# A change to a kernel

A Trainium2 kernel in raw Bass. Each change is traced through the code before it is run; then its result is given, and at the end why.

## The kernel

This version passes the check below. Parts that the changes do not touch are left out, as marked.

~~~python
import numpy as np
import concourse.bass as bass
from concourse import mybir
F32 = mybir.dt.float32
BF16 = mybir.dt.bfloat16
I32 = mybir.dt.int32
ALU = mybir.AluOpType
ACT = mybir.ActivationFunctionType
AX = mybir.AxisListType
P = 128
NODES, FEAT = 6250, 128
EDGES = 206250
HEADS0, HEADS1 = 4, 8
EDGE_DIM = 16
GROUP = 8
CHUNK_GROUPS = 12
CHUNK_TILES = GROUP * CHUNK_GROUPS
# ... lines 18 to 20 left out
TILES = -(-EDGES // P)
CHUNKS = -(-TILES // CHUNK_TILES)
TILES0 = CHUNKS * CHUNK_TILES
GROUPS0 = TILES0 // GROUP
GROUPS1 = -(-TILES // GROUP)
# ... lines 26 to 28 left out
NODE_ROWS = NODE_BLOCKS * P
MROW = FEAT + HEADS0
XROW = MROW + HEADS0
PARTS = 3
WIN = 42
KWIN = PARTS * WIN
# ... lines 35 to 38 left out
RING_COLS = 2 * CHUNK_TILES * XROW
# ... lines 40 to 47 left out
def counter(eng, name):
    reg = eng.alloc_register(name)
    eng.reg_mov(reg, 0)
    return reg
def window_starts(eng, regs, base_row, first_group, pass_no):
    eng.reg_load(regs, base_row[0:1, bass.DynSlice(first_group, len(regs))])
    out = []
    for reg in regs:
        eng.reg_add(reg, reg, pass_no * WIN)
        eng.reg_alu(reg, reg, NODES, op=ALU.min)
        out.append(eng.snap(reg, min_val=0, max_val=NODES))
    return out
# ... lines 60 to 63 left out
    return eng.snap(reg, min_val=0, max_val=NODE_ROWS - FIN_NODES)
def wait_here(eng, sem, value, gate):
    eng.wait_ge(sem, value)
    eng.sem_inc(gate, 1)
def program(nc, xT, xpad, src_idx0, src_tile, dst_tile, dst_row, dst_runs, base_rep, last_rep, base_row,
            ea_turned, ea, ew, w_linT, w_lin, att, w_edge, att_edge, wqkvT, rows, fin_row, ident, iota, node_of, own_tile, sel, sel_heads, fold,
            out):
    S = nc.alloc_semaphore
    def sb(name, shape, dt=F32):
        return nc.alloc_sbuf_tensor(name, shape, dt).ap()
    x_table = nc.dram_tensor("x_table", [NODE_ROWS, XROW], F32, kind="Internal").ap()
    ai_table = nc.dram_tensor("ai_table", [NODE_ROWS, PARTS, HEADS0], BF16, kind="Internal").ap()
    q_table = nc.dram_tensor("q_table", [NODE_ROWS, PARTS, FEAT], BF16, kind="Internal").ap()
    x1_table = nc.dram_tensor("x1_table", [NODE_ROWS, FEAT], F32, kind="Internal").ap()
    kv_table = nc.dram_tensor("kv_table", [NODE_ROWS, 2 * FEAT], F32, kind="Internal").ap()
# ... lines 79 to 83 left out
    drel = sb("drel", [P, TILES0])
    base_sb = sb("base_sb", [1, GROUPS0], I32)
    passes_sb = sb("passes_sb", [P, 1], I32)
    fin_sb = sb("fin_sb", [1, CHUNKS], I32)
    rows_sb = sb("rows_sb", [P, 3 * FEAT])
    w_sb = sb("w_sb", [P, 3 * FEAT])
    sumT = sb("sumT", [P, NODE_ROWS])
    den_cols = sb("den_cols", [P, NODE_ROWS])
    denT = den_cols[0:HEADS0, :]
    idx1 = den_cols[:, 0:GROUPS1 * GROUP].bitcast(I32)
    we_att = sb("we_att", [P, GROUP * HEADS0])
    base_f = sb("base_f", [P, GROUPS0])
    node_col = sb("node_col", [P, 1])
    node_pass = sb("node_pass", [P, 1])
    ring = sb("ring", [P, RING_COLS])
    work = sb("work", [P, 5 * GROUP * P])
# ... lines 100 to 106 stand in the diff
    bank = [psum[:, i * 512:(i + 1) * 512] for i in range(8)]
    wide = [psum[:, (4 + 2 * i) * 512:(6 + 2 * i) * 512] for i in range(2)]
    dst_i = ring[:, 0:TILES0].bitcast(I32)
    base_i = ring[:, TILES0:TILES0 + GROUPS0].bitcast(I32)
    last_i = ring[:, TILES0 + GROUPS0:TILES0 + 2 * GROUPS0].bitcast(I32)
    span_i = ring[:, TILES0 + 2 * GROUPS0:TILES0 + 3 * GROUPS0].bitcast(I32)
    fin_i = ring[:, TILES0 + 3 * GROUPS0:TILES0 + 3 * GROUPS0 + CHUNKS + 1].bitcast(I32)
    fin_span = ring[:, TILES0 + 3 * GROUPS0 + 32:TILES0 + 3 * GROUPS0 + 32 + CHUNKS].bitcast(I32)
    fin_passes = ring[:, TILES0 + 3 * GROUPS0 + 60:TILES0 + 3 * GROUPS0 + 61].bitcast(I32)
    at = TILES0 + 3 * GROUPS0 + 64
    att_sb = ring[:, at:at + 2 * HEADS0]
    w_lin_sb = ring[:, at + 16:at + 16 + FEAT]
    w_edge_sb = ring[:, at + 160:at + 160 + P]
    att_edge_sb = ring[:, at + 288:at + 288 + HEADS0]
# ... lines 121 to 148 left out
    PIECE_PAIRS = 5
# ... lines 150 to 157 left out
    def prepare_sync(sp):
        sp.dma_start(idx0[0], src_idx0[0, :, :]).then_inc(first_idx_in, 16)
# ... lines 160 to 162 left out
        for i, (first, past) in enumerate(LOADS):
# ... lines 164 to 166 left out
        with sp.Fori(0, PIECES) as i:
            sp.wait_ge(rows_copied, PIECE_PAIRS * (i + 2))
            sp.dma_start(x_table[bass.DynSlice(i * PIECE_NODES, PIECE_NODES), :].rearrange("(b p) w -> p b w", p=P),
                         table_rows[:, bass.DynSlice(i * 2 * PIECE_PAIRS, 2 * PIECE_PAIRS), :]).then_inc(rows_out, 16)
# ... lines 171 to 179 left out
    def prepare_tensor(pe):
        pe.wait_ge(weights_in, 96)
        pe.matmul(bank[0][:, 0:2 * HEADS0], w_lin_sb, att_sb, start=True, stop=True)
        pe.matmul(bank[1][:, 0:HEADS0], w_edge_sb, att_edge_sb, start=True, stop=True).then_inc(folded, 1)
# ... lines 184 to 192 left out
        for load, (first, past) in enumerate(LOADS):
# ... lines 194 to 196 left out
    def prepare_scalar(act):
# ... lines 198 to 202 left out
        for i in range(PIECES):
            for j in range(PIECE_PAIRS):
                act.wait_ge(rows_made, PIECE_PAIRS * i + j + 1)
                pair = table_rows[:, (i * PIECE_PAIRS + j) * 2:(i * PIECE_PAIRS + j) * 2 + 2, :]
                made = pair_ps[j].rearrange("p (b w) -> p b w", b=2)
                act.activation(pair[:, :, 0:FEAT], made[:, :, 0:FEAT], ACT.Copy)
                act.activation(pair[:, :, MROW:XROW], made[:, :, FEAT:FEAT + HEADS0], ACT.Copy).then_inc(rows_copied, 1)
    def prepare_vector(dve):
# ... lines 211 to 215 left out
        dve.tensor_copy(rhs0[:, FEAT:W0], bank[0][:, 0:2 * HEADS0]).then_inc(folded_sb, 1)
# ... lines 217 to 228 left out
        for part in range(1, PARTS):
# ... lines 230 to 256 left out
        dve.tensor_tensor(out=fin_span, in0=fin_i[:, 1:CHUNKS + 1], in1=fin_i[:, 0:CHUNKS], op=ALU.subtract)
        dve.drain()
        dve.tensor_reduce(out=fin_passes, in_=fin_span, axis=AX.X, op=ALU.max)
        dve.drain()
        dve.tensor_scalar(fin_passes, fin_passes, FIN_NODES - 1, None, ALU.add)
        dve.drain()
        dve.tensor_scalar(fin_passes, fin_passes, 9, None, ALU.arith_shift_right)
        dve.drain()
        dve.tensor_tensor(out=passes_sb, in0=passes_sb, in1=fin_passes, op=ALU.max).then_inc(prologue_over, 1)
    shared = dict(
        x_table=x_table, ai_table=ai_table, q_table=q_table, kv_table=kv_table, xpad=xpad,
        ai_out=ai_out, src_idx0=src_idx0, src_tile=src_tile, dst_row=dst_row, dst_runs=dst_runs, ea_turned=ea_turned,
        ea=ea, ew=ew, x1_table=x1_table, fin_sb=fin_sb, rows_sb=rows_sb, w_sb=w_sb, out=out, ident_sb=ident_sb, iota_sb=iota_sb,
# ... lines 270 to 276 stand in the diff
        @block.sync
        def _(eng):
            prepare_sync(eng)
            first[0](eng)
            second[0](eng)
        @block.gpsimd
        def _(eng):
            prepare_gpsimd(eng)
            first[1](eng)
            second[1](eng)
        @block.tensor
        def _(eng):
# ... lines 289 to 292 left out
        def _(eng):
# ... lines 294 to 297 left out
        def _(eng):
# ... lines 299 to 301 left out
def layer0(nc, S, sb, shared):
    k = shared
    GP = GROUP * P
    cut = [0]
    def part(cols):
        cut[0] += cols
        return k["work"][:, cut[0] - cols:cut[0]]
    onehot = [part(GROUP * WIN).rearrange("p (t n) -> p t n", t=GROUP) for _ in range(2)]
    message = [part(GROUP * MROW).rearrange("p (t f) -> p t f", t=GROUP) for _ in range(2)]
    sum_rows = [part(MROW)[0:WIN, :] for _ in range(2)]
    onehotT = [part(GP // 2).bitcast(BF16)[0:KWIN, :] for _ in range(2)]
# ... lines 313 to 336 left out
    q_ps, kv_ps = k["bank"][0], [k["bank"][4], k["bank"][5]]
# ... lines 338 to 357 left out
    dst_all = k["dst_all"]
    ea_pair = [sb(f"ea_pair{i}", [P, 2, P]) for i in range(2)]
    idx = k["idx0"]
# ... lines 361 to 364 left out
    iota_pass = k["bank"][3][:, 0:WIN]
    node_at = [k["bank"][3][0:KWIN, 64 + u:65 + u] for u in range(2)]
# ... lines 367 to 369 left out
    ahead, back = k["ahead"], k["back"]
# ... lines 371 to 381 left out
    sum_ps = [k["bank"][1 + u][:, 0:WIN] for u in range(2)]
    den_ps = [k["bank"][1 + u][0:HEADS0, P:P + WIN] for u in range(2)]
    idx_in = k["idx0_in"]
# ... lines 385 to 390 left out
    dst_in = [S(f"dst_in{i}") for i in range(2)]
    dst_used = S("dst_used")
    onehotT_made = S("onehotT_made")
# ... lines 394 to 396 left out
    msg_made = S("msg_made")
    rows_summed = S("rows_summed")
    sum_rows_copied = S("sum_rows_copied")
    summed = S("summed")
# ... lines 401 to 411 left out
    sp_gate = S("sp_gate")
    pe_gate = S("pe_gate")
# ... lines 414 to 417 left out
    pool_gate = S("pool_gate")
    dve_gate = S("dve_gate")
    act_gate = S("act_gate")
# ... lines 421 to 426 left out
    def on_sync(sp):
        wait_here(sp, k["prologue_over"], 1, sp_gate)
        passes = sp.value_load(k["passes_sb"][0:1, 0:1], min_val=1, max_val=MAX_PASSES)
        visit = counter(sp, "sp_visit0")
        regs = [sp.alloc_register(f"sp_base0{u}") for u in range(2)]
        fin_visit = counter(sp, "sp_fin_visit")
        fin_reg = sp.alloc_register("sp_fin")
        def finish(s):
            with sp.Fori(0, passes) as r:
                v = sp.snap(fin_visit)
                start = rows_start(sp, fin_reg, k["fin_sb"], s, r)
                sp.wait_ge(x_fin_used, v + 1)
                sp.dma_start(blocks(x_fin), k["xpad"][bass.DynSlice(start, FIN_NODES), :]
                             .rearrange("(b p) f -> p b f", p=P)).then_inc(x_fin_in, 16)
                sp.reg_add(fin_visit, fin_visit, 1)
        def chunk(s):
            sp.wait_ge(runs_used, s + 1)
            sp.dma_start(runs_dst, k["dst_runs"][bass.DynSlice(s, 1), :, :].rearrange("o p n -> (o p) n"))\
              .then_inc(runs_in, 16)
            with sp.Fori(0, passes) as r:
                with sp.Fori(0, HALF // 2) as i:
                    for e in range(2):
                        v = sp.snap(visit)
                        first_group = s * CHUNK_GROUPS + 4 * i + 2 * e
                        sp.wait_ge(ea_used, v + 1)
                        sp.dma_start(ea_pair[e], k["ea_turned"][bass.DynSlice(first_group, 2), :, :]
                                     .rearrange("g p e -> p g e")).then_inc(ea_in[e], 16)
                        starts = window_starts(sp, regs, k["base_sb"], first_group, r)
                        for u in range(2):
                            sp.wait_ge(dst_used, 2 * v + u + 1)
                            sp.dma_start(dst_all[u], k["dst_row"][0:1, bass.DynSlice((first_group + u) * GP, GP)]
                                         .to_broadcast([P, GP])).then_inc(dst_in[u], 16)
                            sp.wait_ge(scores_added, 2 * v + u + 1)
                            sp.dma_start(ai_win[:, bass.DynSlice((4 * i + 2 * e + u) * (ROWS + HEADS0), HEADS0)],
                                         k["ai_table"][bass.DynSlice(starts[u], WIN), :, :].rearrange("n s h -> (n s) h"))\
                              .then_inc(ai_in[u], 16)
                        sp.reg_add(visit, visit, 1)
# ... lines 464 to 470 left out
    def on_gpsimd(pool):
        ALL = 16 * CHUNK_TILES
        RAW = 16 * RAW_TILES
        def follow(t, s):
            if t < 16:
                wait_here(pool, dve_to_pe, STEPS * s - STEPS + (2 if t == 8 else 4), pool_gate)
            elif t == 16:
                wait_here(pool, shifted, s, pool_gate)
            elif t == 20:
                wait_here(pool, msg_made, s * CHUNK_GROUPS - CHUNK_GROUPS + 1, pool_gate)
            elif t < 72:
                wait_here(pool, sum_rows_copied, s * CHUNK_GROUPS - CHUNK_GROUPS + (t - 20) // 4, pool_gate)
            elif t == 72:
                wait_here(pool, fin_turned, s, pool_gate)
            elif t == 92:
                wait_here(pool, q_part_copied, s + 1, pool_gate)
        def chunk(h, nth, s, tiles, before, following, first=False):
            if not first:
                wait_here(pool, idx_in[h], 16 * (nth if h == 0 else nth + 1), pool_gate)
                wait_here(pool, rows_released, s + 1, pool_gate)
            for t in range(RAW_TILES if first else 0, tiles):
                if t >= 8 and t % 4 == 0 and not first:
                    follow(t, s)
                pool.indirect_dma_start(x_rows[:, h * CHUNK_TILES + t, :], None, k["x_table"],
                                        bass.IndirectOffsetOnAxis(idx[h][:, t:t + 1], 0))\
                    .then_inc(gathered[h], 16)
                if t == (RAW_TILES if first else 4):
                    if before is not None:
                        pool.wait_ge(gathered[1 - h], before)
                        pool.sem_inc(chunk_ready, 1)
                    if following is not None:
                        pool.dma_start(idx[1 - h], k["src_idx0"][bass.DynSlice(following, 1), :, :]
                                       .rearrange("o p n -> (o p) n")).then_inc(idx_in[1 - h], 16)
                    else:
                        pool.dma_start(idx[1 - h], k["src_tile"][:, 0:CHUNK_TILES]).then_inc(idx_in[1 - h], 16)
        chunk(0, 0, 0, CHUNK_TILES, None, 1, True)
        PAIRS = CHUNKS // 2 - 1
# ... lines 508 to 512 left out
        pool.wait_ge(gathered[0], ALL * (PAIRS + 1) + 16 * LAST_TILES - RAW)
        pool.sem_inc(chunk_ready, 1)
        pool.wait_ge(idx_in[1], 16 * (PAIRS + 2))
        wait_here(pool, k["prologue_over"], 1, pool_gate)
# ... lines 517 to 521 left out
    def on_tensor(pe):
# ... lines 523 to 525 left out
        fin_visit = counter(pe, "pe_fin_visit")
# ... lines 527 to 624 left out
        def finish():
            with pe.Fori(0, passes) as r:
                v = pe.snap(fin_visit)
                turn_slot(v)
                query()
                for half in range(2):
                    key_values(half)
                pe.reg_add(fin_visit, fin_visit, 1)
# ... lines 633 to 670 left out
    def on_scalar(act):
# ... lines 672 to 702 left out
        fin_visit = counter(act, "act_fin_visit")
# ... lines 704 to 737 left out
        def finish(s):
            with act.Fori(0, passes) as r:
                finish_slot(s, r)
# ... lines 741 to 751 left out
    def on_vector(dve):
# ... lines 753 to 755 left out
        fin_visit = counter(dve, "dve_fin_visit")
        c_visit = counter(dve, "dve_c_visit0")
        regs = [dve.alloc_register(f"dve_base0{u}") for u in range(2)]
        last_regs = [dve.alloc_register(f"dve_last0{u}") for u in range(LAST_GROUPS)]
        before = dve.alloc_register("dve_base_before0")
# ... lines 761 to 766 left out
        for credit, n in ((rows_released, 2), (ea_used, 2), (dst_used, 2), (scores_added, 2), (runs_used, 1),
                          (summed, 2), (x_fin_used, 1), (fin_written, 1), (q_part_copied, 1)):
# ... lines 769 to 771 left out
            dve.tensor_copy(k["node_pass"], k["node_col"])
# ... lines 773 to 779 left out
        def scores_onehot(u, v, group):
            dve.tensor_scalar(node_at[u], k["node_pass"][0:KWIN, :], k["base_f"][0:KWIN, bass.DynSlice(group, 1)],
                              None, ALU.add)
# ... lines 783 to 785 left out
            dve.tensor_tensor(out=onehotT[u], in0=dst_all[u][0:KWIN, :], in1=node_at[u].to_broadcast([KWIN, GP]),
                              op=ALU.is_equal).then_inc(onehotT_made, 1)
# ... lines 788 to 804 left out
        def maxima(s):
# ... lines 806 to 814 left out
            dve.tensor_tensor_scan(ahead, edge_change[:, 0:RUN], runs_ps, NEG, ALU.add, ALU.max).then_inc(dve_to_pe, 1)
# ... lines 816 to 840 left out
            dve.tensor_tensor_scan(*scan_back, NEG, ALU.add, ALU.max).then_inc(dve_to_pe, 1)
# ... lines 842 to 858 left out
            first = dve.snap(regs[0], min_val=0, max_val=NODES)
# ... lines 860 to 865 left out
        def make(u, s, tile):
            dve.tensor_tensor(out=onehot[u], in0=iota_pass.unsqueeze(1).to_broadcast([P, GROUP, WIN]),
                              in1=k["drel"][:, bass.DynSlice(s * CHUNK_TILES + tile, GROUP)].unsqueeze(2)
                              .to_broadcast([P, GROUP, WIN]), op=ALU.is_equal)
            dve.tensor_tensor(
# ... lines 871 to 875 left out
                op=ALU.mult).then_inc(msg_made, 1)
        def add(u, start, group):
            dve.wait_ge(summed, group + 3)
            for sums, part in ((k["sumT"], sum_ps[u]), (k["denT"], den_ps[u])):
                window = sums[:, bass.DynSlice(start, WIN)]
                last = dve.tensor_tensor(out=window, in0=window, in1=part, op=ALU.add)
            last.then_inc(sums_added, 1)
        def roots(nth, times, by_pool):
# ... lines 884 to 886 left out
            dve.tensor_scalar(rstd[nth], mv[nth][:, :, 1], LN_EPS, None, ALU.add).then_inc(var_made, 1)
            wait_here(dve, root_made, times, dve_gate)
        def finish(s, by_pool=False):
# ... lines 890 to 892 left out
            with dve.Fori(0, passes) as r:
# ... lines 894 to 917 left out
                dve.tensor_tensor(out=z, in0=z, in1=beta, op=ALU.add).then_inc(affine_made, 1)
# ... lines 919 to 937 left out
        def messages(s):
            wait_here(dve, fin_written, dve.snap(fin_visit) + 1, dve_gate)
            first_pass()
            with dve.Fori(0, passes) as r:
                def pair(g, first):
                    v = dve.snap(c_visit)
                    d = dve.snap(d_visit)
                    tile = 2 * g * GROUP
                    make(0, s, tile)
                    scores_onehot(0, d, (s + 1) * CHUNK_GROUPS + 2 * g)
                    if not first:
                        add(1, dve.snap(before, min_val=0, max_val=NODES), 2 * v - 1)
                    make(1, s, tile + GROUP)
                    scores_onehot(1, d, (s + 1) * CHUNK_GROUPS + 2 * g + 1)
                    starts = window_starts(dve, regs, k["base_sb"], s * CHUNK_GROUPS + 2 * g, r)
                    dve.reg_mov(before, starts[1])
                    add(0, starts[0], 2 * v)
                    dve.reg_add(c_visit, c_visit, 1)
                    dve.reg_add(d_visit, d_visit, 1)
# ... lines 957 to 963 left out
        def last_messages(s):
            wait_here(dve, fin_written, dve.snap(fin_visit) + 1, dve_gate)
            first_pass()
            with dve.Fori(0, passes) as r:
                done = 2 * dve.snap(c_visit)
                for g in range(LAST_GROUPS + 2):
                    if 2 <= g < LAST_GROUPS:
                        wait_here(dve, rows_summed, done + g - 1, dve_gate)
# ... lines 972 to 1000 left out
    shared.update(kv_out=kv_out, first_over=first_over)
    return on_sync, on_gpsimd, on_tensor, on_scalar, on_vector
def spread(dve, y, stats, mv, count):
    for b in range(count):
        dve.bn_stats(stats[:, b, :], y[:, b, :])
    dve.drain()
    for b in range(count):
        dve.bn_aggr(mv[:, b, :], stats[:, b, :])
    dve.drain()
def inverse_root(dve, root, var, scratch):
# ... lines 1011 to 1013 left out
    dve.tensor_scalar(less_half, var, LN_EPS, -0.5, ALU.add, ALU.mult)
    dve.drain()
    dve.tensor_scalar(root.bitcast(I32), root.bitcast(I32), 1, None, ALU.arith_shift_right)
    dve.drain()
    dve.tensor_scalar(root.bitcast(I32), root.bitcast(I32), -1, ROOT_MAGIC, ALU.mult, ALU.add)
    for _ in range(3):
        dve.drain()
        dve.tensor_tensor(out=t, in0=root, in1=root, op=ALU.mult)
        dve.drain()
        dve.tensor_tensor(out=t, in0=t, in1=less_half, op=ALU.mult)
        dve.drain()
        dve.scalar_tensor_tensor(out=root, in0=t, scalar=1.5, in1=root, op0=ALU.add, op1=ALU.mult)
    dve.drain()
# ... lines 1027 to 1047 stand in the diff
    stats = part(6 * FIN).rearrange("p (b w) -> p b w", b=FIN)
    mv = part(2 * FIN).rearrange("p (b w) -> p b w", b=FIN)
# ... lines 1050 to 1074 stand in the diff
    root_made = S("root1_made")
    rows_made = S("rows1_made")
    written = S("written")
    pe_gate = S("pe1_gate")
    act_gate = S("act1_gate")
# ... lines 1080 to 1168 stand in the diff
                wait_here(pe, rows_made, v + 1, pe_gate)
                wait_here(pe, sums_copied, v + 1, pe_gate)
                for b in range(FIN):
# ... lines 1172 to 1204 stand in the diff
            act.sem_inc(credit, n)
        def finish(s, due):
            with act.Fori(0, passes) as r:
                v = act.snap(fin_visit)
                start = rows_start(act, fin_reg, k["fin_sb"], s, r)
# ... lines 1210 to 1216 stand in the diff
                act.wait_ge(root_made, v + 1)
                for b in range(FIN):
                    last = act.activation(o[:, b * FEAT:(b + 1) * FEAT], y_ps[:, b * FEAT:(b + 1) * FEAT], ACT.Identity,
                                          bias=shift[:, b:b + 1], scale=rstd[:, b:b + 1])
                last.then_inc(rows_made, 1)
                act.drain()
                act.dma_start(rows_of(k["out"]), blocks(o)).then_inc(written, 16)
# ... lines 1224 to 1239 stand in the diff
        dve.tensor_copy(iota_pass, k["iota_sb"])
# ... lines 1241 to 1285 stand in the diff
                wait_here(dve, x1_in, 16 * (v + 1), dve_gate)
                wait_here(dve, fin_turned, v + 2, dve_gate)
                dve.tensor_tensor(out=y_ps, in0=y_ps, in1=x1_fin, op=ALU.add).then_inc(x1_used, 1)
                dve.drain()
                spread(dve, blocks(y_ps), stats, mv, FIN)
                inverse_root(dve, rstd, mv[:, :, 1], newton)
# ... lines 1292 to 1337 stand in the diff
           L0_gnn_att_src, L0_gnn_att_dst, L0_gnn_att_edge, L0_gnn_bias, L0_gnn_ln_gamma, L0_gnn_ln_beta,
           L1_gnn_Wq, L1_gnn_Wk, L1_gnn_Wv):
    import concourse.bacc as bacc
    from concourse.bass_utils import run_bass_kernel_spmd
    f32, i32 = np.float32, np.int32
    x = np.asarray(x)
# ... lines 1344 to 1346 left out
    dst_p = np.concatenate([dst, np.full(slots - EDGES, NODES, i32)])
    slots1 = GROUPS1 * GROUP * P
    ea = np.concatenate([np.asarray(edge_attr_128), np.zeros((slots1 - EDGES, FEAT), f32)])
# ... lines 1350 to 1400 left out
~~~

## The check

Each version is built for the chip and then run in the instruction-level simulator with its race detector on. The run must end, and the outputs must be finite and agree with the reference within bounds. A version can fail by a data race, a semaphore race, a deadlock, NaN or inf, wrong values, a read of memory that it has not written, or a refusal by the build. The simulator fills memory that was never written with NaN and refuses most reads of bytes that still belong to an earlier tile. The race detector takes semaphore waits and drains, with what follows from them, as order. Queue order serves between TensorE's matmuls and transposes, except in the row-tile case below; on another engine it does not order a compute instruction's write after an earlier compute instruction's read, whatever the distance. It also counts as data races, when nothing orders them, two engines on one PSUM bank and 32-partition quadrant, reads included; two matmuls from different row tiles of one tiling mode into one bank and quadrant; and two Pool instructions in which different Q7 cores both read or both write the same 16 partitions, the cores being counted from each operand's start partition. A wait on an engine's compute instruction covers its earlier compute instructions. Most reads of SBUF or PSUM bytes last written under another tensor's name are refused, padding included.

## Change 1, to the kernel above

~~~diff
--- before.py
+++ after.py
@@ -100,7 +100,8 @@
     score = sb("score", [P, HEADS0, CHUNK_TILES])
     ahead = sb("ahead", [P, RUN])
     back = sb("back", [P, RUN])
-    dst_all = [sb(f"dst_all{i}", [P, GROUP * P], I32) for i in range(2)]
+    dst_pair = sb("dst_pair", [P, 2 * GROUP * P], I32)
+    dst_all = [dst_pair[:, i * GROUP * P:(i + 1) * GROUP * P] for i in range(2)]
     idx0 = [sb(f"idx{i}", [P, CHUNK_TILES], I32) for i in range(2)]
     idx0_in = [S(f"idx_in{i}") for i in range(2)]
     psum = nc.alloc_psum_tensor("psum", [P, 8 * 512], F32).ap()
@@ -270,7 +271,7 @@
         node_col=node_col, node_pass=node_pass, sel_sb=sel_sb, sel_heads_sb=sel_heads_sb, fold_sb=fold_sb,
         drel=drel, base_f=base_f, base_sb=base_sb, passes_sb=passes_sb, sumT=sumT, denT=denT,
         rhs0=rhs0, raw_rows=raw_rows, raw_in=raw_in, prologue_over=prologue_over, ahead=ahead, back=back, score=score,
-        we_att=we_att, ring=ring, idx0=idx0, idx0_in=idx0_in, idx1=idx1, work=work, dst_all=dst_all, psum=psum, bank=bank, wide=wide)
+        we_att=we_att, ring=ring, idx0=idx0, idx0_in=idx0_in, idx1=idx1, work=work, dst_all=dst_all, dst_pair=dst_pair, psum=psum, bank=bank, wide=wide)
     first = layer0(nc, S, sb, shared)
     second = layer1(nc, S, sb, shared)
     with nc.Block() as block:
@@ -1027,21 +1028,28 @@
 def layer1(nc, S, sb, shared):
     k = shared
     GP = GROUP * P
-    SLOTS = 4
+    PAIR_TILES = 2 * GROUP
+    BUFS = 3
+    PAIRS = GROUPS1 // 2
+    CHUNK_PAIRS = CHUNK_GROUPS // 2
+    TAIL_PAIRS = PAIRS - CHUNK_PAIRS * (CHUNKS - 1)
+    LAST_PAIR_TILES = TILES - (PAIRS - 1) * PAIR_TILES
+    LAST_BUF = (PAIRS - 1) % BUFS
+    assert PAIRS * 2 == GROUPS1 and CHUNK_PAIRS % (2 * BUFS) == 0 and 2 < TAIL_PAIRS <= CHUNK_PAIRS
     cut = [0]
     def part(cols):
         cut[0] += cols
         return k["ring"][:, cut[0] - cols:cut[0]]
-    tiles3 = lambda t: t.rearrange("p (t n) -> p t n", t=GROUP)
-    kv = [tiles3(part(2 * GP)) for _ in range(SLOTS)]
-    w = [tiles3(part(GP)) for _ in range(SLOTS)]
-    q_win = [part(FEAT // 2).bitcast(BF16)[0:KWIN, :] for _ in range(SLOTS)]
-    prod = tiles3(part(GP))
+    tiles3 = lambda t: t.rearrange("p (t n) -> p t n", t=PAIR_TILES)
+    kv = [tiles3(part(4 * GP)) for _ in range(BUFS)]
+    w = [part(2 * GP) for _ in range(2)]
+    q_win = [[part(FEAT // 2).bitcast(BF16)[0:KWIN, :] for _ in range(2)] for _ in range(2)]
+    prod = part(2 * GP)
+    message = [tiles3(part(2 * GP)) for _ in range(2)]
     iota_pass = k["bank"][1][:, 0:WIN]
-    message = [tiles3(part(GP)) for _ in range(2)]
+    node_at = k["bank"][1][0:KWIN, 64:66]
+    alpha = k["bank"][1][:, P:P + PAIR_TILES * HEADS1]
     idx = k["idx1"]
-    alpha = k["bank"][1][:, P:P + GROUP * HEADS1]
-    node_at = [k["bank"][1][0:KWIN, 64 + u:65 + u] for u in range(2)]
     edge_w = part(GROUPS1 * GROUP)
     blocks = lambda t: t.rearrange("p (b f) -> p b f", b=FIN)
     x1_fin, sT, o = (part(FIN_NODES) for _ in range(3))
@@ -1050,25 +1058,30 @@
     rstd, shift, newton = part(FIN), part(FIN), part(2 * FIN)
     assert cut[0] <= RING_COLS
     y_ps = k["bank"][0][:, 0:FIN_NODES]
-    GW = GROUP * WIN
-    onehot = [tiles3(k["work"][:, u * GW:(u + 1) * GW]) for u in range(SLOTS)]
-    onehotT = [k["work"][:, SLOTS * GW + u * GP // 2:SLOTS * GW + (u + 1) * GP // 2].bitcast(BF16)[0:KWIN, :] for u in range(2)]
-    dst_all = k["dst_all"]
-    sum_ps = [k["wide"][0][:, u * 512:u * 512 + WIN] for u in range(2)]
-    q_ps = [k["psum"][:, 2 * 512:4 * 512], k["wide"][1]]
+    GW = PAIR_TILES * WIN
+    onehot = [tiles3(k["work"][:, u * GW:(u + 1) * GW]) for u in range(2)]
+    onehotT = k["work"][:, 2 * GW:2 * GW + GP].bitcast(BF16)[0:KWIN, :]
+    assert 2 * GW + GP <= 5 * GP
+    dst_pair = k["dst_pair"]
+    sum_ps = [k["bank"][4 + u][:, 0:WIN] for u in range(2)]
+    q_ps = [k["psum"][:, 2 * 512:4 * 512], k["psum"][:, 6 * 512:8 * 512]]
+    q_both = k["psum"].rearrange("p (u c) -> p u c", u=2)[:, :, GP:2 * GP]
+    by_group = lambda t: t.rearrange("p (u c) -> p u c", u=2)
     edge_w_in = S("edge_w_in")
     idx_in = S("idx1_in")
     x1_in = S("x1_in")
-    kv_in = [S(f"kv_in{i}") for i in range(SLOTS)]
+    kv_in = [S(f"kv_in{i}") for i in range(BUFS)]
     last_kv_in = S("last_kv_in")
-    w_in = [S(f"w1_in{i}") for i in range(SLOTS)]
-    q_in = [S(f"q_in{i}") for i in range(SLOTS)]
-    dst_in = [S(f"dst1_in{i}") for i in range(2)]
+    w_in = [S(f"w1_in{i}") for i in range(2)]
+    q_in = [S(f"q_in{i}") for i in range(2)]
+    dst_in = S("dst1_in")
     onehotT_made = S("onehot1T_made")
     q_spread = S("q_spread")
+    q_used = S("q_used")
     msg_made = S("msg1_made")
     summed = S("summed1")
     added = S("added1")
+    base_moved = S("base_moved")
     x1_used = S("x1_used")
     sums_copied = S("sums1_copied")
     fin_turned = S("fin1_turned")
@@ -1080,89 +1093,81 @@
     dve_gate = S("dve1_gate")
     pool_gate = S("pool1_gate")
     sp_gate = S("sp1_gate")
-    ROUNDS = -(-GROUPS1 // SLOTS)
-    LAST_ROUND = GROUPS1 - (ROUNDS - 1) * SLOTS
-    LAST_GROUP_TILES = TILES - (GROUPS1 - 1) * GROUP
-    CHUNK_ROUNDS = CHUNK_GROUPS // SLOTS
-    TAIL_ROUNDS = ROUNDS - 1 - CHUNK_ROUNDS * (CHUNKS - 1)
-    assert LAST_ROUND == 2 and CHUNK_ROUNDS * SLOTS == CHUNK_GROUPS and TAIL_ROUNDS == 2
-    def counters(eng, name):
-        return [counter(eng, f"{name}_{what}1") for what in ("groups", "rounds", "full_rounds")]
-    def values(eng, counts):
-        groups, rounds, full = (eng.snap(reg) for reg in counts)
-        return groups, [rounds if j < LAST_ROUND else full for j in range(SLOTS)]
-    def count_round(eng, counts, groups):
-        eng.reg_add(counts[0], counts[0], groups)
-        eng.reg_add(counts[1], counts[1], 1)
-        if groups == SLOTS:
-            eng.reg_add(counts[2], counts[2], 1)
+    MSG_CREDIT = BUFS
     def on_sync(sp):
         passes = sp.value_load(k["passes_sb"][0:1, 0:1], min_val=1, max_val=MAX_PASSES)
-        counts = counters(sp, "sp")
-        regs = [sp.alloc_register(f"sp_base1{u}") for u in range(SLOTS)]
-        def one_round(i, groups, r):
-            n0, _ = values(sp, counts)
-            starts = window_starts(sp, regs, k["base_sb"], SLOTS * i, r)
-            for j in range(groups):
-                sp.wait_ge(onehotT_made, n0 + j + 1)
-                sp.dma_start(dst_all[j % 2], k["dst_row"][0:1, bass.DynSlice((SLOTS * i + j) * GP, GP)]
-                             .to_broadcast([P, GP])).then_inc(dst_in[j % 2], 16)
-                sp.wait_ge(msg_made, n0 + j + 1)
-                sp.dma_start(q_win[j], k["q_table"][bass.DynSlice(starts[j], WIN), :, :].rearrange("n s f -> (n s) f"))\
-                  .then_inc(q_in[j], 16)
-                sp.dma_start(w[j].rearrange("p t f -> p (t f)"), k["ea"][bass.DynSlice(SLOTS * i + j, 1), :, :]
-                             .rearrange("o p n -> (o p) n")).then_inc(w_in[j], 16)
-            count_round(sp, counts, groups)
-        wait_here(sp, msg_made, SLOTS, sp_gate)
+        due = counter(sp, "sp_due1")
+        sp.reg_add(due, due, 1)
+        regs = [sp.alloc_register(f"sp_base1{u}") for u in range(CHUNK_GROUPS)]
+        def chunk(c, pairs):
+            sp.reg_load(regs[:2 * pairs], k["base_sb"][0:1, bass.DynSlice(CHUNK_GROUPS * c, 2 * pairs)])
+            for i in range(pairs):
+                e = i % 2
+                first_group = CHUNK_GROUPS * c + 2 * i
+                turn = sp.snap(due)
+                sp.wait_ge(onehotT_made, turn)
+                sp.dma_start(dst_pair, k["dst_row"][0:1, bass.DynSlice(first_group * GP, 2 * GP)]
+                             .to_broadcast([P, 2 * GP])).then_inc(dst_in, 16)
+                sp.wait_ge(q_spread, turn)
+                for u in range(2):
+                    start = sp.snap(regs[2 * i + u], min_val=0, max_val=NODES)
+                    sp.dma_start(q_win[e][u], k["q_table"][bass.DynSlice(start, WIN), :, :].rearrange("n s f -> (n s) f"))\
+                      .then_inc(q_in[e], 16)
+                sp.wait_ge(q_used, turn)
+                sp.dma_start(by_group(w[e]), k["ea"][bass.DynSlice(first_group, 2), :, :].rearrange("g p n -> p g n"))\
+                  .then_inc(w_in[e], 16)
+                sp.reg_add(due, due, 1)
+        wait_here(sp, msg_made, MSG_CREDIT, sp_gate)
         sp.dma_start(idx, k["src_tile"]).then_inc(idx_in, 16)
         sp.wait_ge(k["first_over"], 1)
         with sp.Fori(0, passes) as r:
-            wait_here(sp, msg_made, values(sp, counts)[0] + SLOTS, sp_gate)
-            with sp.Fori(0, ROUNDS - 1) as i:
-                one_round(i, SLOTS, r)
-            one_round(ROUNDS - 1, LAST_ROUND, r)
+            wait_here(sp, msg_made, sp.snap(due) + (MSG_CREDIT - 1), sp_gate)
+            wait_here(sp, base_moved, r + 1, sp_gate)
+            with sp.Fori(0, CHUNKS - 1) as c:
+                chunk(c, CHUNK_PAIRS)
+            chunk(CHUNKS - 1, TAIL_PAIRS)
     def on_gpsimd(pool):
         passes = pool.value_load(k["passes_sb"][0:1, 0:1], min_val=1, max_val=MAX_PASSES)
-        counts = counters(pool, "pool")
-        SUMS_DUE = 6
-        def one_round(i):
-            n0 = values(pool, counts)[0]
-            groups = SLOTS if i < ROUNDS - 1 else LAST_ROUND
-            for j in range(groups):
-                wait_here(pool, msg_made, n0 + j + 1, pool_gate)
-                for t in range(GROUP):
-                    if t == SUMS_DUE:
-                        wait_here(pool, summed, n0 + j + 1, pool_gate)
-                    tile = (SLOTS * i + j) * GROUP + t
-                    if tile >= TILES:
-                        continue
-                    if tile == CHUNK_TILES:
-                        pool.wait_ge(idx_in, 16)
-                    index = k["idx0"][1] if tile < CHUNK_TILES else idx
-                    pool.indirect_dma_start(kv[j][:, t, :], None, k["kv_table"],
-                                            bass.IndirectOffsetOnAxis(index[:, tile:tile + 1], 0))\
-                        .then_inc(last_kv_in if SLOTS * i + j == GROUPS1 - 1 else kv_in[j], 16)
-            count_round(pool, counts, groups)
+        done = counter(pool, "pool_pairs1")
+        SUMS_DUE = 12
+        def pair(p):
+            n = pool.snap(done)
+            wait_here(pool, msg_made, n + p + MSG_CREDIT - BUFS + 1, pool_gate)
+            for t in range(PAIR_TILES):
+                if t == SUMS_DUE:
+                    wait_here(pool, summed, n + p + 2, pool_gate)
+                tile = p * PAIR_TILES + t
+                if tile >= TILES:
+                    continue
+                if tile == CHUNK_TILES:
+                    pool.wait_ge(idx_in, 16)
+                index = k["idx0"][1] if tile < CHUNK_TILES else idx
+                pool.indirect_dma_start(kv[p % BUFS][:, t, :], None, k["kv_table"],
+                                        bass.IndirectOffsetOnAxis(index[:, tile:tile + 1], 0))\
+                    .then_inc(last_kv_in if p == PAIRS - 1 else kv_in[p % BUFS], 16)
         wait_here(pool, k["kv_out"], passes * (16 * CHUNKS), pool_gate)
         with pool.Fori(0, passes) as r:
-            wait_here(pool, msg_made, values(pool, counts)[0] + SLOTS, pool_gate)
-            for i in range(ROUNDS):
-                one_round(i)
+            wait_here(pool, msg_made, pool.snap(done) + MSG_CREDIT, pool_gate)
+            for p in range(PAIRS):
+                pair(p)
+            pool.reg_add(done, done, PAIRS)
     def on_tensor(pe):
         passes = pe.value_load(k["passes_sb"][0:1, 0:1], min_val=1, max_val=MAX_PASSES)
-        counts = counters(pe, "pe")
-        def spread(j):
-            for t in range(GROUP):
-                last = pe.matmul(q_ps[j % 2][:, t * P:(t + 1) * P], onehotT[j % 2][:, t * P:(t + 1) * P], q_win[j],
-                                 start=True, stop=True)
+        done = counter(pe, "pe_pairs1")
+        fin_visit = counter(pe, "pe_fin_visit1")
+        def spread(e):
+            for u in range(2):
+                for t in range(GROUP):
+                    last = pe.matmul(q_ps[u][:, t * P:(t + 1) * P], onehotT[:, u * GP + t * P:u * GP + (t + 1) * P], q_win[e][u],
+                                     start=True, stop=True)
             last.then_inc(q_spread, 1)
-        def sums(n, j):
-            pe.wait_ge(msg_made, n + SLOTS + 1)
-            for t in range(GROUP):
-                last = pe.matmul(sum_ps[j % 2], message[j % 2][:, t, :], onehot[j][:, t, :],
-                                 start=t == 0, stop=t == GROUP - 1)
+        def sums(n, e):
+            pe.wait_ge(msg_made, n + MSG_CREDIT + 1)
+            for u in range(2):
+                for t in range(GROUP):
+                    last = pe.matmul(sum_ps[u], message[e][:, u * GROUP + t, :], onehot[e][:, u * GROUP + t, :],
+                                     start=t == 0, stop=t == GROUP - 1)
             last.then_inc(summed, 1)
-        fin_visit = counter(pe, "pe_fin_visit1")
         def finish():
             with pe.Fori(0, passes) as r:
                 v = pe.snap(fin_visit)
@@ -1172,33 +1177,28 @@
                     last = pe.transpose(y_ps[:, b * P:(b + 1) * P], sT[:, b * P:(b + 1) * P], k["ident_sb"])
                 last.then_inc(fin_turned, 1)
                 pe.reg_add(fin_visit, fin_visit, 1)
-        def one_round(groups, slot_due=False):
-            n0 = values(pe, counts)[0]
-            for j in range(groups):
-                sums(n0 + j, j)
-                if groups == SLOTS:
-                    spread((j + 2) % SLOTS)
-                if slot_due and j == 0:
+        def chunk(pairs, slot_due, last_chunk=False):
+            n = pe.snap(done)
+            for i in range(pairs):
+                if not last_chunk or i + 1 < pairs:
+                    pe.wait_ge(q_used, n + i + 3)
+                    spread((i + 1) % 2)
+                sums(n + i, i % 2)
+                if slot_due and i == 0:
                     finish()
-            count_round(pe, counts, groups)
+            pe.reg_add(done, done, pairs)
         with pe.Fori(0, passes) as r:
-            wait_here(pe, onehotT_made, values(pe, counts)[0] + 4, pe_gate)
-            for j in range(2):
-                spread(j)
-            with pe.Fori(0, CHUNK_ROUNDS) as i:
-                one_round(SLOTS)
+            wait_here(pe, onehotT_made, pe.snap(done) + 2, pe_gate)
+            spread(0)
+            chunk(CHUNK_PAIRS, False)
             with pe.Fori(1, CHUNKS - 1) as c:
-                one_round(SLOTS, True)
-                with pe.Fori(1, CHUNK_ROUNDS) as i:
-                    one_round(SLOTS)
-            one_round(SLOTS, True)
-            one_round(SLOTS)
-            one_round(LAST_ROUND)
+                chunk(CHUNK_PAIRS, True)
+            chunk(TAIL_PAIRS, True, True)
             finish()
     def on_scalar(act):
         act.dma_start(edge_w, k["ew"]).then_inc(edge_w_in, 16)
         passes = act.value_load(k["passes_sb"][0:1, 0:1], min_val=1, max_val=MAX_PASSES)
-        groups = counter(act, "act_groups1")
+        done = counter(act, "act_pairs1")
         fin_visit = counter(act, "act_fin_visit1")
         fin_reg = act.alloc_register("act_fin1")
         for credit, n in ((x1_used, 1), (fin_turned, 1), (rows_made, 1), (written, 16)):
@@ -1210,7 +1210,7 @@
                 rows_of = lambda table: table[bass.DynSlice(start, FIN_NODES), :].rearrange("(b p) f -> p b f", p=P)
                 act.wait_ge(x1_used, v + 1)
                 act.dma_start(blocks(x1_fin), rows_of(k["x1_table"])).then_inc(x1_in, 16)
-                wait_here(act, added, act.snap(groups) + due + 2, act_gate)
+                wait_here(act, added, act.snap(done) + due, act_gate)
                 act.wait_ge(fin_turned, v + 1)
                 act.activation(sT, k["sumT"][:, bass.DynSlice(start, FIN_NODES)], ACT.Copy).then_inc(sums_copied, 1)
                 wait_here(act, written, 16 * (v + 1), act_gate)
@@ -1224,16 +1224,21 @@
                 act.reg_add(fin_visit, fin_visit, 1)
         with act.Fori(0, passes) as r:
             with act.Fori(0, CHUNKS - 1) as s:
-                finish(s, s * CHUNK_GROUPS + CHUNK_GROUPS)
-            finish(CHUNKS - 1, GROUPS1)
-            act.reg_add(groups, groups, GROUPS1)
+                finish(s, s * CHUNK_PAIRS + CHUNK_PAIRS)
+            finish(CHUNKS - 1, PAIRS)
+            act.reg_add(done, done, PAIRS)
         wait_here(act, written, 16 * act.snap(fin_visit) + 16, act_gate)
     def on_vector(dve):
         passes = dve.value_load(k["passes_sb"][0:1, 0:1], min_val=1, max_val=MAX_PASSES)
-        counts = counters(dve, "dve")
-        regs = [dve.alloc_register(f"dve_base1{u}") for u in range(SLOTS)]
-        before = dve.alloc_register("dve_base_before1")
-        for credit, n in ((onehotT_made, 2), (q_spread, 2), (msg_made, SLOTS), (added, 2), (summed, 2)):
+        due = counter(dve, "dve_due1")
+        dve.reg_add(due, due, 3)
+        dst_due = counter(dve, "dve_dst_due1")
+        kv_uses = [counter(dve, f"dve_kv_uses{what}") for what in ("_long", "_short")]
+        w_uses = [counter(dve, f"dve_w_uses{e}") for e in range(2)]
+        fin_visit = counter(dve, "dve_fin_visit1")
+        regs = [dve.alloc_register(f"dve_base1{u}") for u in range(CHUNK_GROUPS)]
+        held = [dve.alloc_register(f"dve_base_before1{u}") for u in range(2)]
+        for credit, n in ((onehotT_made, 1), (q_spread, 2), (q_used, 2), (msg_made, MSG_CREDIT), (summed, 3), (base_moved, 1)):
             dve.sem_inc(credit, n)
         dve.memset(k["sumT"], 0.0)
         dve.wait_ge(k["first_over"], 1)
@@ -1241,45 +1246,23 @@
         dve.tensor_copy(k["node_pass"], k["node_col"])
         dve.drain()
         dve.wait_ge(edge_w_in, 16)
-        def make_onehot(i, n, j, nth):
-            dve.tensor_scalar(node_at[j % 2], k["node_pass"][0:KWIN, :], k["base_f"][0:KWIN, bass.DynSlice(i, 1)], None, ALU.add)
-            dve.drain()
-            dve.wait_ge(dst_in[j % 2], 8 * n + 16 - 8 * (j % 2))
-            dve.wait_ge(q_spread, n + 1)
-            dve.wait_ge(q_in[j], 16 * (nth + 1))
-            dve.tensor_tensor(out=onehotT[j % 2], in0=dst_all[j % 2][0:KWIN, :], in1=node_at[j % 2].to_broadcast([KWIN, GP]),
-                              op=ALU.is_equal).then_inc(onehotT_made, 1)
-            dve.tensor_tensor(out=onehot[j], in0=iota_pass.unsqueeze(1).to_broadcast([P, GROUP, WIN]),
-                              in1=k["drel"][:, bass.DynSlice(i * GROUP, GROUP)].unsqueeze(2)
-                              .to_broadcast([P, GROUP, WIN]), op=ALU.is_equal)
-        def messages(i, n, j, nth, rows_in, rows_due):
-            dve.wait_ge(rows_in, rows_due)
-            dve.wait_ge(q_spread, n + 3)
-            q = tiles3(q_ps[j % 2])
-            dve.tensor_tensor(out=q, in0=q, in1=kv[j][:, :, 0:FEAT], op=ALU.mult)
-            dve.drain()
-            dve.wait_ge(w_in[j], 16 * (nth + 1))
-            dve.tensor_tensor(out=prod, in0=q, in1=w[j], op=ALU.mult)
-            dve.drain()
-            dve.tensor_reduce(out=alpha, in_=prod.rearrange("p t (h d) -> p (t h) d", h=HEADS1),
-                              axis=AX.X, op=ALU.add)
-            dve.drain()
-            by_tile = alpha.rearrange("p (t h) -> p t h", h=HEADS1)
-            dve.scalar_tensor_tensor(
-                out=by_tile, in0=by_tile, scalar=(FEAT // HEADS1) ** -0.5,
-                in1=edge_w[:, bass.DynSlice(i * GROUP, GROUP)].unsqueeze(2).to_broadcast([P, GROUP, HEADS1]),
-                op0=ALU.mult, op1=ALU.mult)
-            dve.drain()
-            dve.tensor_tensor(
-                out=message[j % 2].rearrange("p t (h d) -> p t h d", h=HEADS1),
-                in0=kv[j][:, :, FEAT:].rearrange("p t (h d) -> p t h d", h=HEADS1),
-                in1=by_tile.unsqueeze(3).to_broadcast([P, GROUP, HEADS1, FEAT // HEADS1]),
-                op=ALU.mult).then_inc(msg_made, 1)
-        def add(n, j, start):
-            dve.wait_ge(summed, n + 3)
-            window = k["sumT"][:, bass.DynSlice(start, WIN)]
-            dve.tensor_tensor(out=window, in0=window, in1=sum_ps[j % 2], op=ALU.add).then_inc(added, 1)
-        fin_visit = counter(dve, "dve_fin_visit1")
+        def make_node_at(group):
+            dve.tensor_scalar(node_at, k["base_f"][0:KWIN, bass.DynSlice(group, 2)], k["node_pass"][0:KWIN, :], None, ALU.add)
+        def make_onehotT(e, uses, spread_due):
+            dve.reg_add(dst_due, dst_due, 16)
+            dve.wait_ge(dst_in, dve.snap(dst_due))
+            if spread_due is not None:
+                dve.wait_ge(q_spread, spread_due)
+            dve.wait_ge(q_in[e], 32 * (uses + 1))
+            dve.tensor_tensor(out=by_group(onehotT), in0=by_group(dst_pair)[0:KWIN, :, :],
+                              in1=node_at.unsqueeze(2).to_broadcast([KWIN, 2, GP]), op=ALU.is_equal).then_inc(onehotT_made, 1)
+        def make_onehot(e, group):
+            dve.tensor_tensor(out=onehot[e], in0=iota_pass.unsqueeze(1).to_broadcast([P, PAIR_TILES, WIN]),
+                              in1=k["drel"][:, bass.DynSlice(group * GROUP, PAIR_TILES)].unsqueeze(2)
+                              .to_broadcast([P, PAIR_TILES, WIN]), op=ALU.is_equal)
+        def add(u, reg):
+            window = k["sumT"][:, bass.DynSlice(dve.snap(reg, min_val=0, max_val=NODES), WIN)]
+            return dve.tensor_tensor(out=window, in0=window, in1=sum_ps[u], op=ALU.add)
         def finish():
             with dve.Fori(0, passes) as r:
                 v = dve.snap(fin_visit)
@@ -1292,46 +1275,84 @@
                 dve.scalar_tensor_tensor(out=shift, in0=mv[:, :, 0], scalar=-1.0, in1=rstd, op0=ALU.mult, op1=ALU.mult)\
                    .then_inc(root_made, 1)
                 dve.reg_add(fin_visit, fin_visit, 1)
-        def one_round(i, groups, first, r, slot_due=False):
-            n0, uses = values(dve, counts)
-            starts = window_starts(dve, regs, k["base_sb"], SLOTS * i, r)
-            for j in range(groups):
-                if groups == SLOTS:
-                    ahead = (j + 2) % SLOTS
-                    make_onehot(SLOTS * i + j + 2, n0 + j + 2, ahead, uses[ahead] if j < 2 else uses[ahead] + 1)
-                if groups < SLOTS and j == groups - 1:
-                    rows_in, rows_due = last_kv_in, 16 * LAST_GROUP_TILES * (r + 1)
+        def chunk(c, pairs, r, first_chunk=False, last_chunk=False):
+            dve.reg_load(regs[:2 * pairs], k["base_sb"][0:1, bass.DynSlice(CHUNK_GROUPS * c, 2 * pairs)])
+            long_uses, short_uses = (dve.snap(reg) for reg in kv_uses)
+            even_odd = [dve.snap(reg) for reg in w_uses]
+            for i in range(pairs):
+                e, buf = i % 2, i % BUFS
+                group = CHUNK_GROUPS * c + 2 * i
+                sums_of = held if i == 0 else regs[2 * i - 2:2 * i]
+                adding = not (first_chunk and i == 0)
+                turn = dve.snap(due)
+                if last_chunk and i == pairs - 1:
+                    dve.wait_ge(last_kv_in, 16 * LAST_PAIR_TILES * (r + 1))
                 else:
-                    rows_in, rows_due = kv_in[j], 16 * GROUP * ((uses[j] if j < LAST_ROUND - 1 else uses[-1]) + 1)
-                messages(SLOTS * i + j, n0 + j, j, uses[j], rows_in, rows_due)
-                if slot_due and j == 1:
+                    dve.wait_ge(kv_in[buf], 16 * PAIR_TILES * ((long_uses if buf == 0 else short_uses) + i // BUFS + 1))
+                dve.wait_ge(q_spread, turn)
+                dve.tensor_tensor(out=q_both.rearrange("p u (t f) -> p u t f", t=GROUP),
+                                  in0=q_both.rearrange("p u (t f) -> p u t f", t=GROUP),
+                                  in1=kv[buf].rearrange("p (u t) f -> p u t f", u=2)[:, :, :, 0:FEAT], op=ALU.mult)
+                if adding:
+                    dve.wait_ge(summed, turn)
+                    add(0, sums_of[0])
+                dve.drain()
+                dve.wait_ge(w_in[e], 16 * (even_odd[e] + i // 2 + 1))
+                dve.tensor_tensor(out=by_group(prod), in0=q_both, in1=by_group(w[e]), op=ALU.mult).then_inc(q_used, 1)
+                if adding:
+                    add(1, sums_of[1]).then_inc(added, 1)
+                dve.drain()
+                dve.tensor_reduce(out=alpha, in_=prod.rearrange("p (t d) -> p t d", d=FEAT // HEADS1), axis=AX.X, op=ALU.add)
+                if not last_chunk or i + 2 < pairs:
+                    make_node_at(group + 4)
+                dve.drain()
+                by_tile = alpha.rearrange("p (t h) -> p t h", h=HEADS1)
+                dve.scalar_tensor_tensor(
+                    out=by_tile, in0=by_tile, scalar=(FEAT // HEADS1) ** -0.5,
+                    in1=edge_w[:, bass.DynSlice(group * GROUP, PAIR_TILES)].unsqueeze(2).to_broadcast([P, PAIR_TILES, HEADS1]),
+                    op0=ALU.mult, op1=ALU.mult)
+                if not last_chunk or i + 1 < pairs:
+                    make_onehot(1 - e, group + 2)
+                dve.drain()
+                dve.tensor_tensor(
+                    out=message[e].rearrange("p t (h d) -> p t h d", h=HEADS1),
+                    in0=kv[buf][:, :, FEAT:].rearrange("p t (h d) -> p t h d", h=HEADS1),
+                    in1=by_tile.unsqueeze(3).to_broadcast([P, PAIR_TILES, HEADS1, FEAT // HEADS1]),
+                    op=ALU.mult).then_inc(msg_made, 1)
+                dve.reg_add(due, due, 1)
+                if not last_chunk or i + 2 < pairs:
+                    make_onehotT(e, even_odd[e] + i // 2 + 1, dve.snap(due))
+                if i == 1 and not first_chunk:
                     finish()
-                if j:
-                    add(n0 + j - 1, j - 1, starts[j - 1])
-                elif not first:
-                    add(n0 - 1, SLOTS - 1, dve.snap(before, min_val=0, max_val=NODES))
-            dve.reg_mov(before, starts[groups - 1])
-            count_round(dve, counts, groups)
+            for u in range(2):
+                dve.reg_mov(held[u], regs[2 * pairs - 2 + u])
+            dve.reg_add(kv_uses[0], kv_uses[0], -(-pairs // BUFS))
+            dve.reg_add(kv_uses[1], kv_uses[1], pairs // BUFS)
+            for e in range(2):
+                dve.reg_add(w_uses[e], w_uses[e], (pairs + 1 - e) // 2)
         with dve.Fori(0, passes) as r:
-            n0, uses = values(dve, counts)
-            for j in range(2):
-                make_onehot(j, n0 + j, j, uses[j])
-            one_round(0, SLOTS, True, r)
-            with dve.Fori(1, CHUNK_ROUNDS) as i:
-                one_round(i, SLOTS, False, r)
+            before = [dve.snap(reg) for reg in w_uses]
+            make_node_at(0)
+            make_onehot(0, 0)
+            dve.drain()
+            make_onehotT(0, before[0], None)
+            dve.drain()
+            make_node_at(2)
+            dve.drain()
+            make_onehotT(1, before[1], dve.snap(due))
+            chunk(0, CHUNK_PAIRS, r, first_chunk=True)
             with dve.Fori(1, CHUNKS - 1) as c:
-                one_round(CHUNK_ROUNDS * c, SLOTS, False, r, True)
-                with dve.Fori(1, CHUNK_ROUNDS) as i:
-                    one_round(CHUNK_ROUNDS * c + i, SLOTS, False, r)
-            one_round(ROUNDS - 3, SLOTS, False, r, True)
-            one_round(ROUNDS - 2, SLOTS, False, r)
-            one_round(ROUNDS - 1, LAST_ROUND, False, r)
-            dve.drain()
-            add(values(dve, counts)[0] - 1, LAST_ROUND - 1, dve.snap(before, min_val=0, max_val=NODES))
+                chunk(c, CHUNK_PAIRS, r)
+            chunk(CHUNKS - 1, TAIL_PAIRS, r, last_chunk=True)
+            dve.wait_ge(summed, dve.snap(due))
+            add(0, held[0])
+            dve.drain()
+            add(1, held[1]).then_inc(added, 1)
             finish()
             dve.drain()
             for numbers in (k["node_pass"], iota_pass):
                 dve.tensor_scalar(numbers, numbers, float(WIN), None, ALU.add)
+            dve.tensor_scalar(k["base_sb"], k["base_sb"], WIN, NODES, ALU.add, ALU.min).then_inc(base_moved, 1)
             dve.drain()
     return on_sync, on_gpsimd, on_tensor, on_scalar, on_vector
 def kernel(x, src, dst, edge_attr_128, edge_attr_16, edge_weight1, L0_gnn_W_lin, L0_gnn_W_edge,
~~~

### Trace

1. Hunks in order.
 - `dst_all` becomes two halves of one tensor `dst_pair`, which is added to `shared`.
 - The layer 1 layout moves to pairs of 16 tiles: three `kv` buffers, two `w`, two pairs of `q_win`, one `onehotT`, two `onehot` and two `message`.
 - PSUM: bank 1 holds `iota_pass`, `node_at` and `alpha`; `q_ps` takes banks 2,3 and 6,7; `sum_ps` takes banks 4 and 5.
 - Semaphores: single `dst_in`, new `q_used` and `base_moved`, and fewer `kv_in`, `w_in` and `q_in`.
 - The five engine programs are rewritten. `on_scalar` now waits on `added` at `act.snap(done) + due`, and the vector engine calls `finish()` at `i == 1`.
 - `base_sb` is advanced in place after each pass.

2. Constants. TILES = 1612, CHUNKS = 17, GROUPS1 = 202, PAIRS = 101, CHUNK_PAIRS = 6, TAIL_PAIRS = 5, LAST_PAIR_TILES = 12. The assert holds: 202 = 202, 6 % 6 = 0, 2 < 5 <= 6.

3. Ring space. RING_COLS = 2*96*136 = 26112. The parts are kv 12288, w 4096, q_win 256, prod 2048, message 4096, edge_w 1616, three of 512 = 1536 and small ones 24+8+4+4+8 = 48. The sum is 25984, which fits. Work uses 2*672 + 1024 = 2368 of 5120.

4. Operands. `q_both` splits PSUM into halves of 2048 columns and takes 1024:2048 of each, which is banks 2,3 and 6,7. Each vector instruction has one PSUM tensor: q with kv, q with w, alpha with edge_w, iota with drel, dst with node_at, alpha with kv, and sumT with `sum_ps`. The Trainium skill's PSUM page allows only one PSUM tensor input per VectorE instruction, and this is met. `alpha` occupies 128:256 of bank 1, clear of 0:42 and 64:66.

5. Does sync overwrite live buffers? For pair n, `turn` = n+1.
 - `onehotT_made` has credit 1, so n+1 means onehotT n-1 is made and `dst_pair` is free.
 - `q_spread` has credit 2, so n+1 means spread n-2 is done, which frees `q_win[e]`.
 - `q_used` has credit 2, so n+1 means product n-2 is done, which frees `w[e]`.
 - At a new pass parity restarts at 0 after pair 100 (also e = 0), but `msg_made` >= due+2 = 104 = 3+101 covers it.

6. Gather buffers. Pair p waits for `msg_made` >= p+1, which means message p-3 with credit 3; that is the previous user of `kv[p % 3]`. Counts per chunk: six pairs give 2 and 2. The tail gives buffer 0 two uses, buffers 1 and 2 one each, and pair 100 goes to `last_kv_in` with 16*12. These match `kv_uses`.

7. Does PE read onehotT too early? First pass: `onehotT_made` >= 2 is met by the first build. At i = 0, `pe.wait_ge(q_used, n + i + 3)` is 3, product 0. The vector engine built onehotT 1 before product 0, so that wait covers it. The next build waits for `q_spread` >= 4, spread 1. Closed, likewise for i = 1.

8. Sums. `sums(n)` waits for message n, and add(1) for pair n-1 precedes that message, so `sum_ps` is free. The add at iteration n waits for `summed` >= n+3 = 3 credits + n. Overlapping windows of add(0) and add(1) have a drain between them. The tail waits for 104 = 3+101.

9. `base_sb` move. Sync waits for `base_moved` >= r+1 with credit 1. Its last reg_load precedes query DMAs that the vector engine waits for before the move. min(min(b+42, N)+42, N) gives the old value. Closed.

10. Is `sumT` stable while the scalar engine copies it? The copy is `act.activation(sT, k["sumT"][:, bass.DynSlice(start, FIN_NODES)], ACT.Copy)`, 512 columns, as the shift by 9 and one-bank `y_ps` show. It waits for `added` and for `fin_turned`, v+1, met by the credit or the previous visit.
 - For s = 0, `added` >= 6. Chunk 0 gives five increments (i = 1..5), and chunk 1 at i = 0 gives the sixth. From there the copy may run.
 - The vector engine goes on: reduce, message of pair 6, then i = 1, where `adding` is true and `sums_of = regs[0:2]`. It waits for `summed` and executes `add(0, sums_of[0])` and `add(1, sums_of[1])`, writing `sumT`. Only after this iteration's `make_onehotT` does `if i == 1 and not first_chunk: finish()` come.

11. Does a wait before those adds follow the copy? The waits are `kv_in`, `q_spread` for spread 7, and `summed` for sums 6. PE issues spread 7 and sums 6 at i = 0, both before its `finish()`, which is where it waits for `sums_copied`. Gathers wait on `msg_made` and `summed` only. Nothing leads back to the scalar copy of this visit.

12. Do the columns meet? A chunk has 12288 edges and the average is 206250/6250 = 33 per node, so about 372 nodes. The copy spans 512 from the chunk's first finish row, so about 140 columns beyond the finished ones, where the next chunk's first windows of 42 lie. The removed code ran `finish()` at j == 1 before `add(n0 + j - 1, ...)`, so no add could fall between the sixth credit and the copy. That protection has gone.

13. Values and progress. The extra columns belong to nodes of the next finish, which would rewrite them, so wrong output does not follow directly. At i = 1 `make_onehotT` waits for spread 8, which PE issues after its `finish()`. With one pass PE needs only the copy and the previous `rows_made`, so this proceeds. With two passes it would need `rows_made` from a vector `finish()` not reached, a hang. Group spans near 31 nodes against 42 and chunk spans near 372 against 512 suggest one pass, though the input lines are not printed.

14. Weighing. The scalar read of `sumT` and the vector adds of the chunk's first pair are unordered in every schedule, starting in chunk 1, before any possible second-pass hang. Remaining doubts are the exact finish rows and the register budget for twelve-register loads, neither printed. The forecast is a data race on `sumT`.

Verdict before the run: it fails with a data race (chance of passing: 12 in 100).

### Result

The version failed with a data race.

~~~text
RaceCondition: Single-core race (core 0)
WRITE(sumT) without proper synchronization with prior op READ(sumT) which is Activation instruction #626, but this WRITE is only synchronized with Activation instructions through #620.
Prior Instruction I-10658 : ACT Activation out=[dt.float32@ring_set+24912:[[26112, 128], [1, 512]]] in=[dt.float32@sumT_set:R[Activation_tmp_10656][[6400, 128], [1, 512]], 0, 1, 0] func=ActivationFunctionType.Copy  update:S[sums1_copied]++1
Current Instruction I-12325 : DVE TensorTensor out=[dt.float32@sumT_set:R[DVE_tmp_12328][[6400, 128], [1, 42]]] in=[dt.float32@sumT_set:R[DVE_tmp_12328][[6400, 128], [1, 42]], dt.float32@psum_set+2048:[[4096, 128], [1, 42]]] op=AluOpType.add 
~~~

## Trying a fix

Steps 10 to 12 found it: Activation #626 is the copy reading 512 columns of `sumT`, and I-12325 is the 42-column `add(0, ...)` from bank 4. The vector engine's `finish()` must precede the adds at `i == 1`; ending iteration 0 with it also removes step 13's wait.

~~~diff
--- before.py
+++ after.py
@@ -1323,5 +1323,5 @@
                 if not last_chunk or i + 2 < pairs:
                     make_onehotT(e, even_odd[e] + i // 2 + 1, dve.snap(due))
-                if i == 1 and not first_chunk:
+                if i == 0 and not first_chunk:
                     finish()
             for u in range(2):
~~~

`finish()` waits for `fin_turned` at v + 2, which PE raises after `sums_copied`, so the copy precedes the next adds. PE reaches its `finish()` after the spread of pair 1 and the sums of pair 0, both fed by iteration 0, and the sixth `added` comes there too, so no cycle appears. Space and counts stay. The remaining risk is a second fault later in the run, such as the tail or the `base_sb` move. Chance of passing: 86 in 100.

The patched version passed the check.

The pass confirms that the pair is now ordered; the patched version was not run on a chip. The patch cures the fault and gives up the overlap of pair 1's product with the finish. "must precede" is too strong: with one pass, by the code, PE's `finish()` ahead of `sums(n + i, i % 2)` would also do, as `summed` would then imply `sums_copied`. The two-pass wait was not shown to run.

## Why change 1 failed

The deciding rule is the check's own: semaphore waits and drains, with what follows from them, make order. `summed` covers sums that PE issued before its `finish()`, so it says nothing of the copy, while `fin_turned` does. The first kernel called `finish()` at `j == 1`, before `add(n0 + j - 1, j - 1, starts[j - 1])`. The missing order is real on a chip; whether output changes is unclear, since the finish rows are not printed.

The trace in hindsight. The forecast was right. Steps 10 to 12 decided it, and the reported pair is theirs. Step 11 is false in "Gathers wait on `msg_made` and `summed` only": `pool.wait_ge(idx_in, 16)` stands there too, and `kv_out` before the loop; neither depends on the copy. Its list of vector waits is also incomplete: `make_onehotT` at i = 0 waits for `dst_in` and `q_in`, and `w_in` stands before `add(1, sums_of[1])`. Sync feeds all three without waiting for the copy, so the conclusion holds.

Step 12's "sixth credit" does not fit the removed code, where the copy waited for the twelfth add, `added` 14 with the credit of 2. Its overlap of about 140 columns and step 13's one pass are estimates on unprinted inputs, and step 13's rewriting by the next finish rests on unprinted rows.

The two-pass hang of step 13 follows from the code but was not run. The patched version lacks it: the last spread that its vector engine awaits before `finish()` is spread 7, which PE issues before its own `finish()`.

To carry over. When a loop is regrouped and a reader is released by a count of adds, find the next add after that count that can write what the reader reads, and check that some wait on its path follows the reader's completion. Recheck this whenever the call holding that wait moves relative to the adds.
